# A change to a kernel

A Trainium2 kernel in raw Bass for eight cores. Each change is traced through the code before it is run; then its result is given, and at the end why.

## The inputs

From the reference program:

~~~python
kernel_name = 'mk_seq_postln_d1_jaxref_2048_6e146e'
def setup_inputs(seed: int = 0):
    np.random.seed(seed)
    _w = jnp.asarray
    def _L0_attn_setup():
        import math
        import jax, jax.numpy as jnp
        import numpy as np
        NUM_HEADS = 16
        HEAD_DIM = 128
        key = jax.random.key(seed)
        k_x, k_q, k_k, k_v, k_o = jax.random.split(key, 5)
        H = 2048
        x = jax.random.normal(k_x, (4, 4096, H), dtype=jnp.float32)
        Wq = jax.random.normal(k_q, (H, H), dtype=jnp.float32) * 0.02
        Wk = jax.random.normal(k_k, (H, H), dtype=jnp.float32) * 0.02
        Wv = jax.random.normal(k_v, (H, H), dtype=jnp.float32) * 0.02
        Wo = jax.random.normal(k_o, (H, H), dtype=jnp.float32) * 0.02
        return {'x': x, 'Wq': Wq, 'Wk': Wk, 'Wv': Wv, 'Wo': Wo}
    _L0_attn_in = _L0_attn_setup()
    def _L0_ffn_setup():
        import jax, jax.numpy as jnp
        import numpy as np
        B, S, D_IN, D_OUT, E, R = (4, 2048, 2048, 2048, 8, 16)
        SCALING = 32.0 / 16.0
        key = jax.random.key(seed)
        ks = jax.random.split(key, 7)
        return {'x': jax.random.normal(ks[0], (B, S, D_IN), jnp.float32), 'base_w': jax.random.normal(ks[1], (D_OUT, D_IN), jnp.float32) * 0.02, 'base_b': jax.random.normal(ks[2], (D_OUT,), jnp.float32) * 0.02, 'router_w': jax.random.normal(ks[3], (E, D_IN), jnp.float32) * 0.02, 'router_b': jax.random.normal(ks[4], (E,), jnp.float32) * 0.02, 'lora_A': jax.random.normal(ks[5], (E, D_IN, R), jnp.float32) * 0.02, 'lora_B': jax.random.normal(ks[6], (E, R, D_OUT), jnp.float32) * 0.02}
    _L0_ffn_in = _L0_ffn_setup()
    _d = {
        "L0_attn_x": _L0_attn_in["x"],
        "L0_attn_Wq": _L0_attn_in["Wq"],
        "L0_attn_Wk": _L0_attn_in["Wk"],
        "L0_attn_Wv": _L0_attn_in["Wv"],
        "L0_attn_Wo": _L0_attn_in["Wo"],
        "L0_ffn_base_w": _L0_ffn_in["base_w"],
        "L0_ffn_base_b": _L0_ffn_in["base_b"],
        "L0_ffn_router_w": _L0_ffn_in["router_w"],
        "L0_ffn_router_b": _L0_ffn_in["router_b"],
        "L0_ffn_lora_A": _L0_ffn_in["lora_A"],
        "L0_ffn_lora_B": _L0_ffn_in["lora_B"],
    }
    _x0 = _d["L0_attn_x"]
    _d["L0_attn_x"] = jax.random.normal(jax.random.fold_in(jax.random.key(seed), 1), (1, 8192, 2048), dtype=_x0.dtype)
    del _x0
    return _d
~~~

## The kernel

This version passes the check below. Parts that the changes do not touch are left out, as marked.

~~~python
import math
import contextlib
import numpy as np
import concourse.bass as bass
import concourse.mybir as mybir
from concourse.bass_utils import run_bass_kernel_spmd
F32 = mybir.dt.float32
F32R = mybir.dt.float32r
AF = mybir.ActivationFunctionType
ALU = mybir.AluOpType
AX = mybir.AxisListType
D = 2048
NTOK = 1024
NH = 16
SCALE = 1.0 / math.sqrt(128.0)
NEG_BIG = -1e30
EPS = 1e-5
MQ, MK, MV, MO, MF = range(5)
P1, P2, P5, P6, P3, P7, P4 = range(7)
NPH = 14
NPAIR = 5 * NPH * 4
FIRST_ROWS_EARLY = [(P1, 0), (P1, 1), (P2, 0), (P2, 1), (P5, 0), (P6, 0), (P4, 0), (P5, 1),
                    (P6, 1), (P3, 0), (P3, 1), (P4, 1), (P7, 0), (P7, 1)]
LAST_ROWS_EARLY = [(P1, 0), (P1, 1), (P2, 0), (P2, 1), (P5, 0), (P6, 0), (P4, 0), (P5, 1),
                   (P6, 1), (P4, 1), (P7, 0), (P7, 1), (P3, 0), (P3, 1)]
ORDER = {MQ: FIRST_ROWS_EARLY, MK: FIRST_ROWS_EARLY, MV: FIRST_ROWS_EARLY,
         MO: LAST_ROWS_EARLY, MF: LAST_ROWS_EARLY}
RING = {P1: (0, 0), P2: (1, 0), P5: (0, 1), P6: (1, 1), P4: (1, 0), P3: (1, 1), P7: (1, 1)}
TRAW = {P5: (0, 0), P7: (0, 1)}
SUMMED = (P5, P6, P4, P7)
SHARED = (P1, P2, P3, P7)
BESIDE = {}
for b in range(16):
    BESIDE.setdefault((MV, b // 2), []).append((4 + 6 * (b % 2), 2 * (b % 2), "score", b))
for b, (m, ph, u) in enumerate(
        [(MV, 11, 11), (MV, 12, 4), (MV, 12, 7), (MV, 12, 9), (MV, 12, 11),
         (MV, 13, 4), (MV, 13, 7), (MV, 13, 9),
         (MO, 0, 11), (MO, 1, 4), (MO, 1, 7), (MO, 1, 9), (MO, 1, 11),
         (MO, 2, 4), (MO, 2, 7), (MO, 2, 9)]):
    BESIDE.setdefault((m, ph), []).append((u, 2 if u in (7, 11) else 0, "av", b))
for k, (m, ph, u) in enumerate(
        [(MO, 13, 4), (MO, 13, 7), (MO, 13, 9), (MO, 13, 11),
         (MF, 0, 4), (MF, 0, 6), (MF, 0, 8), (MF, 0, 10),
         (MF, 1, 4), (MF, 1, 6), (MF, 1, 8), (MF, 1, 10),
         (MF, 2, 4), (MF, 2, 6), (MF, 2, 8), (MF, 2, 10)]):
    BESIDE.setdefault((m, ph), []).append((u, 2 if m == MO and u in (7, 11) else 0, "lt", k))
for n, (ph, u, bk) in enumerate([(0, 7, 2), (0, 9, 3), (0, 11, 2), (0, 13, 3),
                                 (4, 7, 0), (4, 9, 2), (4, 11, 1), (5, 7, 0)]):
# ... lines 49 to 53 left out
WIDTH = {"score": 2, "av": 2, "lt": 2, "lra": 1, "gt": 1}
LT_OF = [(n, 0) for n in range(4)] + [(n, 1) for n in range(4)] + [
    (n, j) for n in range(4, 8) for j in range(2)]
SM_AT = {}
for b in range(8):
    SM_AT[(MV * NPH + b // 2) * 4 + (2 if b % 2 == 0 else 4)] = b
for b, (m, ph, s) in enumerate([(MV, 9, 0), (MV, 9, 2), (MV, 10, 0), (MV, 10, 2),
                                (MO, 0, 0), (MO, 0, 2), (MO, 1, 0), (MO, 1, 2)]):
    SM_AT[(m * NPH + ph) * 4 + s] = 8 + b
SUMS_AT = {}
for n, (m, ph, s) in enumerate([(MO, 12, 1), (MO, 12, 2), (MO, 12, 3), (MO, 13, 0),
                                (MF, 0, 1), (MF, 0, 2), (MF, 1, 0), (MF, 1, 1),
                                (MF, 12, 1), (MF, 12, 2), (MF, 12, 3), (MF, 13, 0)]):
    SUMS_AT[(m * NPH + ph) * 4 + s] = n
NROUND = 8
def build_nc():
    nc = bass.Bass("TRN2", target_bir_lowering=False, dynamic_dma_scratch_size=1024)
    def din(name, shape):
        return nc.dram_tensor(name, shape, F32, kind="ExternalInput").ap()
# ... lines 73 to 81 left out
    d_out = nc.dram_tensor("out", [NTOK, D], F32, kind="ExternalOutput").ap()
    d_qk = [nc.dram_tensor(n, [4, 128, NTOK * 4], F32, kind="Internal").ap()
            for n in ("q_rows", "k_rows")]
    d_v = nc.dram_tensor("v_rows", [NTOK, D], F32, kind="Internal").ap()
    def prod(f):
        return ORDER[f // NPH][f % NPH][0]
    def cols(f):
        return ORDER[f // NPH][f % NPH][1]
    def has_eye(w):
        f, s = w // 4, w % 4
        return (f >= MF * NPH and prod(f) in (P1, P5, P6, P3, P7) and s // 2 == cols(f))
# ... lines 93 to 105 left out
        if not (prod(f) in SHARED and cols(f) == 1):
# ... lines 107 to 110 left out
    def s_first(x):
        return groups[x // 4] * 4 + x % 4
    def s_last(x):
        return s_first(x) + (4 if prod(groups[x // 4]) in SHARED else 0)
    def s_group(m, pi, q=0):
        return 4 * group_of[m * NPH + ORDER[m].index((pi, q))]
# ... lines 117 to 124 left out
    for m in range(5):
        o = m * NPH * 4
        for p in range(4):
            for k, t in (("s1", {MQ: 8, MO: 12, MF: 12}.get(m, 4)),
# ... lines 129 to 131 left out
                sum_at.setdefault(o + t + p, []).append((k, m, p))
    def evicted_dve(f):
        return (f // NPH) * 24 + 2 * max(0, f % NPH - 1)
    def zones(m):
        return (0, 1, 2, 3) if m < MV else (0, 1, 2, 2) if m == MV else (0, 3, 2, 1)
    def stored(m, ph):
        if m > MV:
            return []
        za, zb, zc, zd = zones(m)
        return {P2: [(zc, 0, 0)], P3: [(zd, 0, 1)], P7: [(zb, 1, 1), (za, 1, 0)]}.get(
            ORDER[m][ph][0], [])
    def stores_before(z, q, m, ph=0):
        return sum(zz == z and ORDER[mm][pp][1] == q
                   for mm in range(m + 1) for pp in range(NPH) if (mm, pp) < (m, ph) and mm <= MV
                   for zz, _, _ in stored(mm, pp))
    def out_count(kind, m, ph):
        return sum(k == kind for key in BESIDE if key <= (m, ph) for _, _, k, _ in BESIDE[key])
    OUT = {"score": "sc_out", "av": "av_out", "lt": "lt_out", "lra": "lra_out", "gt": "gt_out"}
    with contextlib.ExitStack() as ctx:
        def sbuf(name, cols):
            return ctx.enter_context(nc.sbuf_tensor(name, [128, cols], F32))
        XR = sbuf("XR", 4 * 4096)
        SR = sbuf("SR", 4 * 2048)
        AC = sbuf("AC", 4 * 4096)
        WH = sbuf("WH", 2 * 2048)
        WR = sbuf("WR", 4 * 1024)
        TW = sbuf("TW", 4 * 1024)
        MISC = sbuf("MISC", 3328)
        I128 = sbuf("I128", 128)
        MSK = sbuf("MSK", 32)
        RB = sbuf("RB", 8)
        EPSV = sbuf("EPSV", 1)
        ST = sbuf("ST", 48)
        SUMS = sbuf("SUMS", 8)
        NEGMU = sbuf("NEGMU", 8)
        SSQ = sbuf("SSQ", 8)
        STD = sbuf("STD", 8)
        RSTD = sbuf("RSTD", 8)
        GS = sbuf("GS", 160)
        PS = ctx.enter_context(nc.psum_tensor("PS", [128, 4096], F32))
        def xq(m, i, j, p=None):
            b = ((1 - i if m == MF else i) * 2 + j) * 4096
            return XR[:, b:b + 4096] if p is None else XR[:, b + p * 1024:b + (p + 1) * 1024]
        QT, KT, QS = MISC[:, 0:1024], MISC[:, 1024:2048], MISC[:, 2048:3072]
        VT = [MISC[:, 0:1024], MISC[:, 1024:2048]]
        BD = MISC[:, 2048:3072]
        AT = AC[:, 3 * 4096:4 * 4096]
        SC = [AT[:, b * 256:(b + 1) * 256] for b in range(16)]
        PT = [MISC[:, 3072:3328]] + SC[:15]
        XT = [(MISC, TW, TW, MISC, TW, TW, TW, TW)[n][:, o:o + 2048]
              for n, o in enumerate((0, 0, 2048, 0, 0, 2048, 0, 2048))]
        LARW = MISC[:, 0:2176]
        LGM = MISC[:, 2176:2720]
        MIDT = [MISC[:, 2720:3232], MISC[:, 0:512]]
        LB_L0 = AC[:, 4096:4096 + 1024]
        LB_L1E = AC[:, 4096 + 1024:4096 + 2048]
        LB_L1 = xq(MF, 0, 0)[:, 0:1024]
        BIAS = xq(MF, 0, 0)[:, 1024:3072]
        JUNK = xq(MF, 1, 0)[:, 0:2048]
        names = (["w_sum", "w_hi", "w_lo", "s1_sum", "s2_sum", "s4_sum", "s3_sum", "s_hi",
                  "s_lo", "mm", "ev_act", "ev_dve", "x12", "x21", "x22", "const_ld",
                  "set_up", "q_ld", "k_ld", "q_arr", "score", "sc_out", "sm_sub", "sm_exp",
                  "at_out", "av_mm", "av_out", "bd_zero", "bd_fill", "ln_sum", "ln_std",
                  "ln_nrm", "lt_mm", "lt_out", "la_ld", "la_diff", "lra_mm", "lra_out",
                  "g_dd", "g_exp", "g_mid", "gt_mm", "gt_out", "lb0_ld", "lb1e_ld", "lb1_ld",
                  "lb_diff", "bias_ld"]
                 + [f"x11_{p}" for p in range(4)] + [f"raw{k}" for k in range(4)]
                 + [f"traw{k}" for k in range(4)] + [f"xt{n}" for n in range(8)]
                 + [f"pst{z}{q}" for z in range(4) for q in range(2)]
                 + ["vt0", "vt1"] + [f"out{k}" for k in range(8)])
        S = {n: ctx.enter_context(nc.semaphore(n)) for n in names}
        block = ctx.enter_context(nc.Block())
        def slot(x, low):
            b = (x % 4) * 2048 + low * 1024
            return SR[:, b:b + 1024]
        def wslot(w, low):
            b = (w % 2) * 2048 + low * 1024
            return WH[:, b:b + 1024]
        def ring(w):
            return WR[:, (w % 4) * 1024:(w % 4 + 1) * 1024]
        def tsum(w):
            return TW[:, (w % 4) * 1024:(w % 4 + 1) * 1024]
        def w_source(w):
            return tsum(w) if prod(w // 4) in SUMMED else ring(w)
        def acc(z, q, h=None):
            b = z * 4096 + q * 2048
            return AC[:, b:b + 2048] if h is None else AC[:, b + h * 1024:b + (h + 1) * 1024]
        def rows(n):
            z = 2 * (n // 4 % 2)
            return (AC[:, z * 4096:(z + 2) * 4096]
                    .rearrange("p (a b e) -> p a b e", a=4, b=4)[:, :, n % 4, :])
        def first_token(n):
            return (512, 0, 0, 512)[n // 4] + n % 4 * 128
        def bank(b, n=1):
            return PS[:, b * 512:(b + n) * 512]
        def s_source(x):
            f, p = groups[x // 4], x % 4
            i, j = {P1: (0, 0), P2: (0, 1), P5: (1, 0), P6: (0, 0),
                    P3: (0, 1), P7: (1, 0), P4: (1, 1)}[prod(f)]
            return xq(f // NPH, i, j, p)
        @block.sync
        def _(sync):
            def load_weights(w):
                f, s = w // 4, w % 4
                m, q, pi = f // NPH, cols(f), prod(f)
                if w >= 4:
                    if prod(f - 1) in SUMMED:
                        sync.wait_ge(S["w_sum"], pre[w - 4])
                    else:
                        sync.wait_ge(S["w_lo"], w - 3)
                sync.dma_start(out=ring(w), in_=d_w[m][RING[pi][0], RING[pi][1], q, s]
                               ).then_inc(S[f"raw{w % 4}"], 16)
                if pi in TRAW:
                    if t_last[w] is not None:
                        sync.wait_ge(S["w_lo"], t_last[w] + 1)
                    if m == MF and pi == P5 and q == 0:
                        sync.wait_ge(S["ln_std"], 8)
                    sync.dma_start(out=tsum(w), in_=d_w[m][TRAW[pi][0], TRAW[pi][1], q, s]
                                   ).then_inc(S[f"traw{w % 4}"], 16)
            def store_quadrants(m, ph):
                q = ORDER[m][ph][1]
                for z, i, l in stored(m, ph):
                    sync.wait_ge(S["ev_dve"], evicted_dve(m * NPH + ph))
                    if m < MV:
                        dst = d_qk[m][l * 2 + q][:, i * 2048:(i + 1) * 2048]
# ... lines 257 to 263 left out
            def load_x(i, j, p, sem):
                sync.dma_start(out=xq(MQ, i, j, p), in_=d_x[i * 2 + j][:, p * 1024:(p + 1) * 1024]
                               ).then_inc(S[sem], 16)
            def quadrants_stored(m, i):
                for ph in range(NPH):
                    q = ORDER[m][ph][1]
                    for z, ii, _ in stored(m, ph):
                        if ii == i:
                            sync.wait_ge(S[f"pst{z}{q}"], 16 * stores_before(z, q, m, ph + 1))
            def load_q(b):
                if b:
                    sync.wait_ge(S["q_arr"], b)
                if b % 8 == 0:
                    quadrants_stored(MQ, b // 8)
                sync.dma_start(out=QT.rearrange("p (g t) -> p g t", g=4),
                               in_=d_qk[MQ][:, :, b * 256:(b + 1) * 256]
                               .rearrange("g p t -> p g t")).then_inc(S["q_ld"], 16)
            def load_k(b):
                if b:
                    sync.wait_ge(S["score"], b)
                if b % 8 == 0:
                    quadrants_stored(MK, b // 8)
                sync.dma_start(out=KT.rearrange("p (g t) -> p g t", g=4),
                               in_=d_qk[MK][:, :, b * 256:(b + 1) * 256]
                               .rearrange("g p t -> p g t")).then_inc(S["k_ld"], 16)
            def load_v(b):
                if b >= 2:
                    sync.wait_ge(S["av_mm"], b - 1)
                else:
                    sync.wait_ge(S["score"], 16)
                if b % 8 < 2:
                    quadrants_stored(MV, b // 8)
                sync.dma_start(out=VT[b % 2].rearrange("p (u d) -> p u d", u=8),
                               in_=d_v[b * 64:(b + 1) * 64, :].rearrange(
                                   "(u t) (g d) -> (t g) u d", u=8, g=16),
                               ).then_inc(S[f"vt{b % 2}"], 16)
            def load_xrows(n):
                if n in (1, 2):
                    sync.wait_ge(S["w_lo"], (MO * NPH + 12) * 4)
                if n == 0:
                    sync.wait_ge(S["av_mm"], 16)
                if n >= 3:
                    sync.wait_ge(S["ln_std"], {3: 1, 4: 2, 5: 3, 6: 5, 7: 6}[n])
                sync.dma_start(out=XT[n], in_=d_xr[first_token(n):first_token(n) + 128, :]
                               ).then_inc(S[f"xt{n}"], 16)
            def store_rows(n):
                sync.wait_ge(S["ln_nrm"], n + 1)
                sync.dma_start(out=d_out[first_token(n):first_token(n) + 128, :].rearrange(
                    "p (a e) -> p a e", a=4), in_=rows(n)).then_inc(S[f"out{n - 8}"], 16)
            for w in range(4):
                load_weights(w)
                load_x(0, 0, w, f"x11_{w}")
            for t in range(NPAIR):
# ... lines 317 to 366 left out
                if m == MO and (ph, s) == (13, 2):
                    sync.wait_ge(S["ln_std"], 4)
                    sync.dma_start(out=LARW, in_=d_larw[:]).then_inc(S["la_ld"], 16)
                if m == MF and (ph, s) == (1, 1):
                    sync.wait_ge(S["lt_mm"], 8)
                    sync.dma_start(out=LB_L0, in_=d_lb[:, 0:1024]).then_inc(S["lb0_ld"], 16)
                    sync.dma_start(out=LB_L1E, in_=d_lb[:, 1024:2048]).then_inc(S["lb1e_ld"], 16)
                if m == MF and (ph, s) == (9, 3):
                    sync.wait_ge(S["s3_sum"], (MF + 1) * 4)
                    sync.wait_ge(S["s_lo"], s_group(MF, P6, 1) + 4)
                    sync.dma_start(out=LB_L1, in_=d_lb[:, 1024:2048]).then_inc(S["lb1_ld"], 16)
                    sync.dma_start(out=BIAS, in_=d_bb[:]).then_inc(S["bias_ld"], 16)
                if m == MF and ph == 13 and s >= 1:
                    store_rows(8 + s - 1)
            for n in range(11, 16):
                store_rows(n)
            for n in range(8):
                sync.wait_ge(S[f"out{n}"], 16)
        @block.tensor
        def _(pe):
            def unit(m, t, j, first, last):
                f = t // 4
                x = 4 * group_of[f] + t % 4
                out = bank(4 * (f % 2) + j)
                for c in range(2):
                    sh = slot(x, 0)[:, c * 512:(c + 1) * 512].bitcast(F32R)
                    sl = slot(x, 1)[:, c * 512:(c + 1) * 512].bitcast(F32R)
                    wh = wslot(t, 0)[:, c * 512:(c + 1) * 512].bitcast(F32R)
                    wl = wslot(t, 1)[:, c * 512:(c + 1) * 512].bitcast(F32R)
                    jj = slice(j * 128, (j + 1) * 128)
                    if m < MV:
                        trio = ((wh[:, jj], sh), (wh[:, jj], sl), (wl[:, jj], sh))
                    else:
                        trio = ((sh[:, jj], wh), (sh[:, jj], wl), (sl[:, jj], wh))
                    for n, (stat, mov) in enumerate(trio):
                        inst = pe.matmul(out, stat, mov, start=(first and c == 0 and n == 0),
                                         stop=(last and c == 1 and n == 2))
                return inst
            def scores(b, bk):
                pe.wait_ge(S["q_arr"], b + 1)
                pe.wait_ge(S["k_ld"], 16 * (b + 1))
                kv = KT.rearrange("p (g t h) -> p t g h", g=4, h=4)
                for u in range(8):
                    inst = pe.matmul(PS[:, bk * 512 + u * 128:bk * 512 + (u + 1) * 128],
                                     QS[:, u * 128:(u + 1) * 128], kv[:, 8 * u:8 * u + 8],
                                     start=(u % 4 == 0), stop=(u % 4 == 3))
                inst.then_inc(S["score"], 1)
            def attend(b, bk):
                pe.wait_ge(S[f"vt{b % 2}"], 16 * (b // 2 + 1))
                pe.wait_ge(S["bd_fill"], b + 1)
                for u in range(8):
                    inst = pe.matmul(PS[:, bk * 512 + u * 128:bk * 512 + (u + 1) * 128],
                                     VT[b % 2][:, u * 128:(u + 1) * 128],
                                     BD[:, u * 128:(u + 1) * 128],
                                     start=(u % 4 == 0), stop=(u % 4 == 3))
                inst.then_inc(S["av_mm"], 1)
            def to_features(k, bk):
                n, j = LT_OF[k]
                pe.wait_ge(S["ln_nrm"], n + 1)
                pe.wait_ge(S["const_ld"], 48)
                for kc in range(8):
                    a, e = (8 * j + kc) // 4, kc % 4
                    inst = pe.matmul(PS[:, bk * 512 + kc * 128:bk * 512 + (kc + 1) * 128],
                                     rows(n)[:, a, e * 128:(e + 1) * 128], I128[:],
                                     is_transpose=True, start=(e == 0), stop=(e == 3))
                inst.then_inc(S["lt_mm"], 1)
# ... lines 433 to 446 left out
            def mid_transposed(i, bk):
                pe.wait_ge(S["g_mid"], i + 1)
                for tb in range(4):
                    inst = pe.matmul(bank(bk)[:, tb * 128:(tb + 1) * 128],
                                     LGM[:, tb * 136:tb * 136 + 128], I128[:],
                                     is_transpose=True, start=(tb == 0), stop=(tb == 3))
                inst.then_inc(S["gt_mm"], 1)
            def low_rank_out(f):
                pi, q = prod(f), cols(f)
                mid = MIDT[0] if pi in (P2, P3) else MIDT[1]
                pe.wait_ge(S["gt_out"], 1 if pi in (P2, P3) else 2)
                if pi == P2:
                    pe.wait_ge(S["lb0_ld"], 16)
                    lb = LB_L0
                elif pi == P4:
                    pe.wait_ge(S["lb_diff"], 1)
                    lb = LB_L0
                else:
                    pe.wait_ge(S["lb1_ld"], 16)
                    lb = LB_L1
                for tb in range(4):
                    inst = pe.matmul(bank(4 * (f % 2) + tb), mid[:, tb * 128:(tb + 1) * 128],
                                     lb[:, q * 512:(q + 1) * 512], start=False, stop=True)
                return inst
            def beside(m, ph, u):
                for k, (uu, bk, kind, n) in enumerate(BESIDE.get((m, ph), ())):
                    if uu != u:
                        continue
                    f = m * NPH + ph - 1
                    if prod(f) == P1:
                        pe.wait_ge(S["ev_act"], (f // NPH) * 2 + cols(f) + 1)
                    else:
                        pe.wait_ge(S["ev_dve"],
                                   evicted_dve(f)
                                   - (1 if bk + WIDTH[kind] <= 2 and f >= MV * NPH else 0))
                    for _, bk0, kind0, n0 in BESIDE[m, ph][:k]:
                        if bk0 < bk + WIDTH[kind] and bk < bk0 + WIDTH[kind0]:
                            pe.wait_ge(S[OUT[kind0]], n0 + 1)
                    at = 4 * (1 - ph % 2) + bk
                    {"score": scores, "av": attend, "lt": to_features, "lra": low_rank_in,
                     "gt": mid_transposed}[kind](n, at)
            for t in range(NPAIR):
                f, s = t // 4, t % 4
                m, ph = f // NPH, f % NPH
                if s == 0 and f >= 2:
                    if prod(f - 2) == P1:
                        pe.wait_ge(S["ev_act"], ((f - 2) // NPH) * 2 + cols(f - 2) + 1)
                    else:
                        pe.wait_ge(S["ev_dve"], evicted_dve(f - 2))
                    for kind in OUT:
                        n = out_count(kind, (f - 1) // NPH, (f - 1) % NPH)
                        if n:
                            pe.wait_ge(S[OUT[kind]], n)
                pe.wait_ge(S["w_lo"], t + 1)
                pe.wait_ge(S["s_lo"], 4 * group_of[f] + s + 1)
                lora = m == MF and prod(f) in (P2, P3, P7, P4)
                for j in range(4):
                    inst = unit(m, t, j, s == 0, s == 3 and not lora)
                    if j < 3:
                        beside(m, ph, s * 4 + j)
                if lora and s == 3:
                    inst = low_rank_out(f)
                inst.then_inc(S["mm"], 1)
                beside(m, ph, s * 4 + 3)
        @block.scalar
        def _(act):
            def weight_high(w):
                if prod(w // 4) in SUMMED or has_eye(w):
                    act.wait_ge(S["w_sum"], pre[w])
                else:
                    act.wait_ge(S[f"raw{w % 4}"], 16 * (w // 4 + 1))
                if w >= 2:
                    act.wait_ge(S["mm"], w - 1)
                act.copy(out=wslot(w, 0).bitcast(F32R), in_=w_source(w)).then_inc(S["w_hi"], 1)
            def split_high(x):
                f, p = groups[x // 4], x % 4
                m, pi = f // NPH, prod(f)
                if pi == P1:
                    if m <= MV:
                        act.wait_ge(S[f"x11_{p}"], 16 * (m + 1))
# ... lines 527 to 544 left out
            def keep_first(f):
# ... lines 546 to 557 left out
                else:
                    act.copy(out=acc(z, q), in_=src).then_inc(S["ev_act"], 1)
            def arrange_q(b):
                act.wait_ge(S["q_ld"], 16 * (b + 1))
                if b:
                    act.wait_ge(S["score"], b)
                act.copy(out=QS.rearrange("p (t g h) -> p g t h", g=4, h=4),
                         in_=QT.rearrange("p (g t h) -> p g t h", g=4, h=4),
                         ).then_inc(S["q_arr"], 1)
            def take_scores(b, bk):
                act.wait_ge(S["score"], b + 1)
                s3 = SC[b].rearrange("p (u c) -> p u c", u=8)
                p3 = bank(bk, 2).rearrange("p (u c) -> p u c", u=8)
                for d in range(4):
                    r = slice(32 * d, 32 * d + 32)
                    inst = act.copy(out=s3[r], in_=p3[r, :, 32 * d:32 * d + 32])
                inst.then_inc(S["sc_out"], 1)
            def exponential(b):
                act.wait_ge(S["sm_sub"], b + 1)
                act.activation(out=SC[b], in_=SC[b], func=AF.Exp,
                               scale=SCALE).then_inc(S["sm_exp"], 1)
            def take_attended(b, bk):
                act.wait_ge(S["av_mm"], b + 1)
                if b == 0:
                    act.wait_ge(S["s3_sum"], (MV + 1) * 4)
                    act.wait_ge(S["s_lo"], s_group(MV, P3) + 4)
                if b == 8:
                    act.wait_ge(S["s_lo"], s_group(MV, P7) + 4)
                i, o = b // 8, (b % 8) * 64
                act.copy(out=XR[:, i * 8192:(i + 1) * 8192].rearrange(
                             "p (h t) -> p h t", h=16)[:, :, o:o + 64],
                         in_=bank(bk, 2).rearrange("p (t h) -> p h t", h=16),
                         ).then_inc(S["av_out"], 1)
            def deviations(n):
                act.wait_ge(S["ln_sum"], n + 1)
                c = n % 8
                junk = XT[n] if n < 8 else JUNK
                act.activation(out=junk.rearrange("p (a e) -> p a e", a=4), in_=rows(n),
                               func=AF.Square, bias=NEGMU[:, c:c + 1],
                               accum_out=SSQ[:, c:c + 1])
                act.drain()
                act.activation(out=STD[:, c:c + 1], in_=SSQ[:, c:c + 1], func=AF.Sqrt,
                               scale=1.0 / D, bias=EPSV[:]).then_inc(S["ln_std"], 1)
            def take_features(k, bk):
                n, j = LT_OF[k]
                act.wait_ge(S["lt_mm"], k + 1)
                if k == 0:
                    act.wait_ge(S["s_lo"], s_group(MO, P7) + 4)
                if k == 8:
                    act.wait_ge(S["s_lo"], s_group(MO, P3) + 4)
                tb, o = n % 4, (8192 if n < 4 else 0) + j * 4096
                act.copy(out=XR[:, o:o + 4096].rearrange(
                             "p (k t) -> p k t", k=8)[:, :, tb * 128:(tb + 1) * 128],
                         in_=bank(bk, 2).rearrange("p (k t) -> p k t", k=8),
                         ).then_inc(S["lt_out"], 1)
            def take_low_rank(n, bk):
                act.wait_ge(S["lra_mm"], n + 1)
                if n == 4:
                    act.wait_ge(S["gt_mm"], 1)
                tb = n % 4
                act.copy(out=LGM[:, tb * 136:(tb + 1) * 136],
                         in_=bank(bk)[:, 0:136]).then_inc(S["lra_out"], 1)
            def gate_exponential(i):
                act.wait_ge(S["g_dd"], i + 1)
                act.activation(out=GS[:, 140:144], in_=GS[:, 136:140],
                               func=AF.Exp).then_inc(S["g_exp"], 1)
            def take_mid(i, bk):
                act.wait_ge(S["gt_mm"], i + 1)
                act.copy(out=MIDT[i], in_=bank(bk)).then_inc(S["gt_out"], 1)
            act.wait_ge(S["set_up"], 1)
            for t in range(-1, NPAIR):
# ... lines 629 to 642 left out
                if t - 1 in SUMS_AT:
                    deviations(SUMS_AT[t - 1])
                for u, bk, kind, n in BESIDE.get((m, ph), ()):
                    if (u + 2) // 4 == s:
# ... lines 647 to 649 left out
                for x in s_at.get(t, ()):
                    if late:
                        split_high(x)
                if m == MK and (ph, s) == (13, 3):
                    arrange_q(0)
                if m == MV and ph < 8 and s in (1, 3) and 2 * ph + (s + 1) // 2 < 16:
                    arrange_q(2 * ph + (s + 1) // 2)
                if m == MF and (ph, s) in ((1, 2), (6, 0)):
                    gate_exponential(0 if ph == 1 else 1)
            for n in range(12, 16):
                deviations(n)
        @block.gpsimd
        def _(pool):
            pool.wait_ge(S["score"], 16)
            pool.memset(BD, 0.0).then_inc(S["bd_zero"], 1)
            pool.wait_ge(S["bd_zero"], 1)
            for b in range(16):
                pool.wait_ge(S["at_out"], b + 1)
                if b:
                    pool.wait_ge(S["av_mm"], b)
                a3 = PT[b].rearrange("p (u c) -> p u c", u=8)
                b3 = BD.rearrange("p (u c) -> p u c", u=8)
                for d in range(4):
                    r = slice(32 * d, 32 * d + 32)
                    inst = pool.tensor_copy(out=b3[r, :, 32 * d:32 * d + 32], in_=a3[r])
                inst.then_inc(S["bd_fill"], 1)
        @block.vector
        def _(dve):
            def weight_sum(w):
                f, s = w // 4, w % 4
                pi = prod(f)
                if not (pi in SUMMED or has_eye(w)):
                    return
                dve.wait_ge(S[f"raw{w % 4}"], 16 * (w // 4 + 1))
                if pi in TRAW:
                    dve.wait_ge(S[f"traw{w % 4}"], 16 * t_loads[w])
                inst = None
                if has_eye(w):
                    blk = tsum(w) if pi == P5 else ring(w)
                    o = (2 * s % 4) * 128
                    for c in range(2):
                        dg = blk[:, c * 640 + o:c * 640 + o + 128]
                        inst = dve.tensor_tensor(dg, dg, I128[:], op=ALU.add)
                    if pi in SUMMED:
                        dve.drain()
                if pi in SUMMED:
                    inst = dve.tensor_tensor(tsum(w), ring(w), tsum(w), op=ALU.subtract)
                inst.then_inc(S["w_sum"], 1)
            def weight_low(w):
                dve.wait_ge(S["w_hi"], w + 1)
                dve.tensor_sub(wslot(w, 1).bitcast(F32R), w_source(w),
                               wslot(w, 0).bitcast(F32R)).then_inc(S["w_lo"], 1)
            def evict(f, h):
                m, q, pi = f // NPH, cols(f), prod(f)
                za, zb, zc, zd = zones(m)
                if m < MV:
                    ps = bank(4 * (f % 2), 4).rearrange(
                        "p (h t) -> p t h", h=4)[:, h * 256:(h + 1) * 256, :]
                else:
                    ps = bank(4 * (f % 2) + 2 * h, 2)
                def add(to, of):
                    a, b = acc(to, q, h), acc(of, q, h)
                    if m < MV:
                        a = a.rearrange("p (t h) -> p t h", h=4)
                        b = b.rearrange("p (t h) -> p t h", h=4)
                    return dve.tensor_tensor(a, ps, b, op=ALU.add)
                def free(z):
                    n = stores_before(z, q, m, f % NPH)
                    if n:
                        dve.wait_ge(S[f"pst{z}{q}"], 16 * n)
                    if m == MO and z == zb:
                        dve.wait_ge(S["bd_fill"], 16)
                    if m == MF:
                        dve.wait_ge(S["lt_mm"], 16)
                dve.wait_ge(S["mm"], 4 * (f + 1))
                if pi == P2:
                    dve.wait_ge(S["ev_act"], 2 * m + q + 1)
                    free(zc)
                    inst = add(zc, za)
                elif pi == P5:
                    free(zb)
                    inst = add(zb, za)
                elif pi == P6:
                    add(zb, zb)
                    inst = add(za, za)
                elif pi == P4:
                    inst = add(za, za)
                elif pi == P3:
                    if m <= MV:
                        free(zd)
                    inst = add(zd if m <= MV else zb, zb)
                else:
                    if m > MV:
                        free(zd)
                    add(zb if m <= MV else zd, zb)
                    inst = add(za, za)
                inst.then_inc(S["ev_dve"], 1)
            def sum_of(k, m, p):
                if k == "s1":
# ... lines 749 to 773 left out
            def split_low(x):
                dve.wait_ge(S["s_hi"], x + 1)
                dve.tensor_sub(slot(x, 1).bitcast(F32R), s_source(x),
                               slot(x, 0).bitcast(F32R)).then_inc(S["s_lo"], 1)
            def softmax_in(b):
                s3 = SC[b].rearrange("p (u c) -> p u c", u=8)
                mx = ST[:, 0:8]
                dve.wait_ge(S["sc_out"], b + 1)
                dve.tensor_tensor(s3, s3, MSK[:].unsqueeze(1).broadcast_to((128, 8, 32)),
                                  op=ALU.add)
                dve.drain()
                dve.reduce_max(mx, s3, axis=AX.X)
                dve.drain()
                dve.tensor_tensor(s3, s3, mx.unsqueeze(2).broadcast_to((128, 8, 32)),
                                  op=ALU.subtract).then_inc(S["sm_sub"], 1)
            def softmax_out(b):
                s3 = SC[b].rearrange("p (u c) -> p u c", u=8)
                sm, rc = ST[:, 16:24], ST[:, 32:40]
                dve.wait_ge(S["sm_exp"], b + 1)
                dve.reduce_sum(sm, s3, axis=AX.X)
                dve.drain()
                dve.reciprocal(rc, sm)
                dve.drain()
                dve.tensor_tensor(s3, s3, rc.unsqueeze(2).broadcast_to((128, 8, 32)),
                                  op=ALU.mult)
                dve.drain()
                dve.transpose(PT[b], SC[b]).then_inc(S["at_out"], 1)
            def row_sums(n):
                m, c = (MO if n < 8 else MF), n % 8
                if n < 8:
                    add = XT[n]
                    dve.wait_ge(S[f"xt{n}"], 16)
                else:
                    add = BIAS
                    dve.wait_ge(S["bias_ld"], 16)
                r = rows(n)
                dve.wait_ge(S["ev_dve"], evicted_dve(m * NPH + (11, 13)[n // 4 % 2]))
                dve.scalar_tensor_tensor(r, r, 1.0, add.rearrange("p (a e) -> p a e", a=4),
                                         op0=ALU.mult, op1=ALU.add,
                                         accum_out=SUMS[:, c:c + 1])
                dve.drain()
                dve.tensor_scalar(NEGMU[:, c:c + 1], SUMS[:, c:c + 1], -1.0 / D, None,
                                  op0=ALU.mult).then_inc(S["ln_sum"], 1)
            def normalise(n):
                c = n % 8
                r = rows(n)
                dve.wait_ge(S["ln_std"], n + 1)
                dve.reciprocal(RSTD[:, c:c + 1], STD[:, c:c + 1])
                dve.drain()
                dve.tensor_scalar(r, r, NEGMU[:, c:c + 1], RSTD[:, c:c + 1], op0=ALU.add,
                                  op1=ALU.mult).then_inc(S["ln_nrm"], 1)
            def g4(a):
                return GS[:, a:a + 32].rearrange("p (b e) -> p b e", b=4)
            def wide(v):
                return v.unsqueeze(2).broadcast_to((128, 4, 8))
            def gates_in(i):
                lg, eq1, l2, eq2 = g4(0), g4(32), g4(64), g4(96)
                m1, m2 = GS[:, 128:132], GS[:, 132:136]
                dve.wait_ge(S["lra_out"], 4 * i + 4)
                dve.tensor_tensor(lg, LGM.rearrange("p (b e) -> p b e", b=4)[:, :, 128:136],
                                  RB[:].unsqueeze(1).broadcast_to((128, 4, 8)), op=ALU.add)
                dve.drain()
                dve.reduce_max(m1, lg, axis=AX.X)
# ... lines 837 to 843 left out
                dve.tensor_tensor(GS[:, 136:140], m2, m1,
                                  op=ALU.subtract).then_inc(S["g_dd"], 1)
                dve.tensor_tensor(eq2, lg, wide(m2), op=ALU.is_equal)
            def gates_out(i):
# ... lines 848 to 852 left out
                dve.drain()
                dve.reciprocal(w1, den)
                dve.drain()
                dve.tensor_scalar(w1, w1, 2.0, None, op0=ALU.mult)
                dve.drain()
                dve.tensor_tensor(w2, e2, w1, op=ALU.mult)
                dve.tensor_tensor(eq1, eq1, wide(w1), op=ALU.mult)
                dve.drain()
                dve.tensor_tensor(eq2, eq2, wide(w2), op=ALU.mult)
                dve.drain()
                dve.tensor_tensor(l2, eq1, eq2, op=ALU.add)
                dve.drain()
                mid = LGM.rearrange("p (b e) -> p b e", b=4)[:, :, 0:128].rearrange(
                    "p b (e r) -> p b e r", r=16)
                dve.tensor_tensor(mid, mid, l2.unsqueeze(3).broadcast_to((128, 4, 8, 16)),
                                  op=ALU.mult).then_inc(S["g_mid"], 1)
            dve.memset(EPSV[:], EPS).then_inc(S["set_up"], 1)
            for t in range(-2, NPAIR + 2):
                f, s = t // 4, t % 4
                m, ph = f // NPH, f % NPH
                if t + 2 < NPAIR:
                    weight_sum(t + 2)
                if 0 <= t + 1 < NPAIR:
                    weight_low(t + 1)
                if t >= 4 and s < 2 and prod(f - 1) != P1:
                    if (m, ph) in ((MV, 0), (MV, 11), (MO, 0)):
                        for h in range(2 - 2 * s):
                            evict(f - 1, h)
                    else:
                        evict(f - 1, s)
                for key in sum_at.get(t, ()):
                    sum_of(*key)
                for x in s_at.get(t, ()):
                    split_low(x)
# ... lines 887 to 892 left out
                if t in SUMS_AT:
                    row_sums(SUMS_AT[t])
                if t - 1 in SUMS_AT:
                    normalise(SUMS_AT[t - 1])
                if m == MF and (ph, s) in ((1, 1), (5, 3)):
                    gates_in(0 if ph == 1 else 1)
                if m == MF and (ph, s) in ((1, 3), (6, 0)):
                    gates_out(0 if ph == 1 else 1)
                if m == MF and (ph, s) == (2, 2):
                    dve.wait_ge(S["lra_mm"], 4)
                    dve.tensor_tensor(LARW[:, 1088:2176], LARW[:, 1088:2176], LARW[:, 0:1088],
                                      op=ALU.subtract).then_inc(S["la_diff"], 1)
                if m == MF and (ph, s) == (4, 2):
                    dve.wait_ge(S["mm"], (MF * NPH + 4) * 4)
                    dve.wait_ge(S["lb1e_ld"], 16)
                    dve.tensor_tensor(LB_L0, LB_L0, LB_L1E,
                                      op=ALU.subtract).then_inc(S["lb_diff"], 1)
            for n in range(12, 16):
                row_sums(n)
            for n in range(12, 16):
                normalise(n)
    return nc
def _tiled_weight(w):
    wt = np.asarray(w, np.float32).T
    return np.ascontiguousarray(
        wt.reshape(2, 4, 2, 128, 2, 2, 512).transpose(0, 4, 5, 1, 3, 2, 6)
        .reshape(2, 2, 2, 4, 128, 1024))
def _prep_inputs(L0_attn_x, L0_attn_Wq, L0_attn_Wk, L0_attn_Wv, L0_attn_Wo,
                 L0_ffn_base_w, L0_ffn_base_b, L0_ffn_router_w, L0_ffn_router_b,
                 L0_ffn_lora_A, L0_ffn_lora_B, n_cores):
# ... lines 923 to 951 left out
def kernel(**inputs):
    n_cores = 8
    nc = build_nc()
    in_maps = _prep_inputs(n_cores=n_cores, **inputs)
    res = run_bass_kernel_spmd(nc, in_maps, core_ids=list(range(n_cores)))
    out = np.concatenate([r["out"] for r in res.results], axis=0)
    return out.reshape(1, n_cores * NTOK, D)
~~~

## The check

Each version is built for the chip and then run in the instruction-level simulator with its race detector on. The run must end, and the outputs must be finite and agree with the reference within bounds. A version can fail by a data race, a semaphore race, a deadlock, NaN or inf, wrong values, a read of memory that it has not written, or a refusal by the build. The simulator fills memory that was never written with NaN and refuses most reads of bytes that still belong to an earlier tile. The race detector takes semaphore waits and drains, with what follows from them, as order. Queue order serves between TensorE's matmuls and transposes, except in the row-tile case below; on another engine it does not order a compute instruction's write after an earlier compute instruction's read, whatever the distance. It also counts as data races, when nothing orders them, two engines on one PSUM bank and 32-partition quadrant, reads included; two matmuls from different row tiles of one tiling mode into one bank and quadrant; and two Pool instructions in which different Q7 cores both read or both write the same 16 partitions, the cores being counted from each operand's start partition. A wait on an engine's compute instruction covers its earlier compute instructions. Most reads of SBUF or PSUM bytes last written under another tensor's name are refused, padding included.

## Change 1, to the kernel above

~~~diff
--- before.py
+++ after.py
@@ -168,6 +168,7 @@
         STD = sbuf("STD", 8)
         RSTD = sbuf("RSTD", 8)
         GS = sbuf("GS", 160)
+        LASTS = sbuf("LASTS", 24)
         PS = ctx.enter_context(nc.psum_tensor("PS", [128, 4096], F32))
         def xq(m, i, j, p=None):
             b = ((1 - i if m == MF else i) * 2 + j) * 4096
@@ -194,7 +195,7 @@
                   "at_out", "av_mm", "av_out", "bd_zero", "bd_fill", "ln_sum", "ln_std",
                   "ln_nrm", "lt_mm", "lt_out", "la_ld", "la_diff", "lra_mm", "lra_out",
                   "g_dd", "g_exp", "g_mid", "gt_mm", "gt_out", "lb0_ld", "lb1e_ld", "lb1_ld",
-                  "lb_diff", "bias_ld"]
+                  "lb_diff", "bias_ld", "last_mm", "part_sum", "last_sum", "last_dev"]
                  + [f"x11_{p}" for p in range(4)] + [f"raw{k}" for k in range(4)]
                  + [f"traw{k}" for k in range(4)] + [f"xt{n}" for n in range(8)]
                  + [f"pst{z}{q}" for z in range(4) for q in range(2)]
@@ -378,10 +379,16 @@
                     sync.dma_start(out=BIAS, in_=d_bb[:]).then_inc(S["bias_ld"], 16)
                 if m == MF and ph == 13 and s >= 1:
                     store_rows(8 + s - 1)
-            for n in range(11, 16):
-                store_rows(n)
+            store_rows(11)
+            for n in range(12, 16):
+                for a in (0, 2):
+                    sync.wait_ge(S["ln_nrm"], 12 + 2 * (n - 12) + a // 2 + 1)
+                    sync.dma_start(out=d_out[first_token(n):first_token(n) + 128,
+                                             a * 512:(a + 2) * 512].rearrange(
+                        "p (a e) -> p a e", a=2), in_=rows(n)[:, a:a + 2, :]
+                        ).then_inc(S[f"out{n - 8}"], 16)
             for n in range(8):
-                sync.wait_ge(S[f"out{n}"], 16)
+                sync.wait_ge(S[f"out{n}"], 16 if n < 4 else 32)
         @block.tensor
         def _(pe):
             def unit(m, t, j, first, last):
@@ -466,7 +473,8 @@
                     lb = LB_L1
                 for tb in range(4):
                     inst = pe.matmul(bank(4 * (f % 2) + tb), mid[:, tb * 128:(tb + 1) * 128],
-                                     lb[:, q * 512:(q + 1) * 512], start=False, stop=True)
+                                     lb[:, q * 512:(q + 1) * 512], start=False,
+                                     stop=f < 5 * NPH - 1)
                 return inst
             def beside(m, ph, u):
                 for k, (uu, bk, kind, n) in enumerate(BESIDE.get((m, ph), ())):
@@ -500,14 +508,22 @@
                 pe.wait_ge(S["w_lo"], t + 1)
                 pe.wait_ge(S["s_lo"], 4 * group_of[f] + s + 1)
                 lora = m == MF and prod(f) in (P2, P3, P7, P4)
+                if f == 5 * NPH - 1 and s >= 2:
+                    continue
                 for j in range(4):
                     inst = unit(m, t, j, s == 0, s == 3 and not lora)
                     if j < 3:
                         beside(m, ph, s * 4 + j)
-                if lora and s == 3:
+                if lora and s == (1 if f == 5 * NPH - 1 else 3):
                     inst = low_rank_out(f)
                 inst.then_inc(S["mm"], 1)
                 beside(m, ph, s * 4 + 3)
+            for j, t in ((0, NPAIR - 2), (1, NPAIR - 2), (0, NPAIR - 1), (1, NPAIR - 1),
+                         (2, NPAIR - 2), (2, NPAIR - 1), (3, NPAIR - 2), (3, NPAIR - 1)):
+                pe.wait_ge(S["w_lo"], t + 1)
+                inst = unit(MF, t, j, False, t == NPAIR - 1)
+                if t == NPAIR - 1:
+                    inst.then_inc(S["last_mm"], 1)
         @block.scalar
         def _(act):
             def weight_high(w):
@@ -598,6 +614,22 @@
                 act.drain()
                 act.activation(out=STD[:, c:c + 1], in_=SSQ[:, c:c + 1], func=AF.Sqrt,
                                scale=1.0 / D, bias=EPSV[:]).then_inc(S["ln_std"], 1)
+            def part_squares(n):
+                act.wait_ge(S["part_sum"], n - 11)
+                c = n % 8
+                act.activation(out=JUNK[:, 0:1536].rearrange("p (a e) -> p a e", a=3),
+                               in_=rows(n)[:, 0:3, :], func=AF.Square, bias=NEGMU[:, c:c + 1],
+                               accum_out=SSQ[:, c:c + 1]).then_inc(S["ln_std"], 1)
+            def last_deviations(n):
+                c, i = n % 8, n - 12
+                act.wait_ge(S["last_sum"], 2 * i + 1)
+                act.activation(out=JUNK[:, 1536:2048], in_=rows(n)[:, 3, :], func=AF.Square,
+                               bias=NEGMU[:, c:c + 1], accum_out=LASTS[:, 4 + i:5 + i])
+                act.drain()
+                act.wait_ge(S["last_sum"], 2 * i + 2)
+                act.activation(out=STD[:, c:c + 1], in_=LASTS[:, 4 + i:5 + i], func=AF.Sqrt,
+                               scale=1.0 / D, bias=LASTS[:, 8 + i:9 + i]
+                               ).then_inc(S["last_dev"], 1)
             def take_features(k, bk):
                 n, j = LT_OF[k]
                 act.wait_ge(S["lt_mm"], k + 1)
@@ -656,8 +688,11 @@
                     arrange_q(2 * ph + (s + 1) // 2)
                 if m == MF and (ph, s) in ((1, 2), (6, 0)):
                     gate_exponential(0 if ph == 1 else 1)
+                if m == MF and ph == 13 and s >= 2:
+                    for n in range(12 if s == 2 else 13, 13 if s == 2 else 16):
+                        part_squares(n)
             for n in range(12, 16):
-                deviations(n)
+                last_deviations(n)
         @block.gpsimd
         def _(pool):
             pool.wait_ge(S["score"], 16)
@@ -814,6 +849,45 @@
                 dve.drain()
                 dve.tensor_scalar(NEGMU[:, c:c + 1], SUMS[:, c:c + 1], -1.0 / D, None,
                                   op0=ALU.mult).then_inc(S["ln_sum"], 1)
+            def part_sums(n):
+                c = n % 8
+                r = rows(n)[:, 0:3, :]
+                dve.wait_ge(S["ev_dve"], evicted_dve(MF * NPH + 12))
+                dve.scalar_tensor_tensor(r, r, 1.0, BIAS[:, 0:1536].rearrange(
+                    "p (a e) -> p a e", a=3), op0=ALU.mult, op1=ALU.add,
+                    accum_out=SUMS[:, c:c + 1])
+                dve.drain()
+                dve.tensor_scalar(NEGMU[:, c:c + 1], SUMS[:, c:c + 1], -1.0 / 1536, None,
+                                  op0=ALU.mult).then_inc(S["part_sum"], 1)
+            def last_sums(n):
+                c, i = n % 8, n - 12
+                r = rows(n)[:, 3, :]
+                dve.wait_ge(S["last_mm"], i + 1)
+                dve.scalar_tensor_tensor(r, bank(4 + i), 1.0, r, op0=ALU.mult, op1=ALU.add,
+                                         accum_out=LASTS[:, i:i + 1]).then_inc(S["last_sum"], 1)
+                dve.drain()
+                dve.wait_ge(S["ln_std"], n + 1)
+                mu, d, nd = (LASTS[:, k + i:k + i + 1] for k in (12, 16, 20))
+                off = LASTS[:, 8 + i:9 + i]
+                dve.tensor_scalar(mu, SUMS[:, c:c + 1], LASTS[:, i:i + 1], -1.0 / D,
+                                  op0=ALU.add, op1=ALU.mult)
+                dve.tensor_scalar(off, SSQ[:, c:c + 1], 1.0 / D, EPS, op0=ALU.mult,
+                                  op1=ALU.add)
+                dve.drain()
+                dve.tensor_tensor(d, mu, NEGMU[:, c:c + 1], op=ALU.subtract)
+                dve.tensor_tensor(nd, NEGMU[:, c:c + 1], mu, op=ALU.subtract)
+                dve.drain()
+                dve.scalar_tensor_tensor(off, d, nd, off, op0=ALU.mult,
+                                         op1=ALU.add).then_inc(S["last_sum"], 1)
+            def last_normalise(n):
+                c, i = n % 8, n - 12
+                dve.wait_ge(S["last_dev"], i + 1)
+                dve.reciprocal(RSTD[:, c:c + 1], STD[:, c:c + 1])
+                dve.drain()
+                for a in (0, 2):
+                    r = rows(n)[:, a:a + 2, :]
+                    dve.tensor_scalar(r, r, LASTS[:, 12 + i:13 + i], RSTD[:, c:c + 1],
+                                      op0=ALU.add, op1=ALU.mult).then_inc(S["ln_nrm"], 1)
             def normalise(n):
                 c = n % 8
                 r = rows(n)
@@ -867,14 +941,14 @@
                 dve.tensor_tensor(mid, mid, l2.unsqueeze(3).broadcast_to((128, 4, 8, 16)),
                                   op=ALU.mult).then_inc(S["g_mid"], 1)
             dve.memset(EPSV[:], EPS).then_inc(S["set_up"], 1)
-            for t in range(-2, NPAIR + 2):
+            for t in range(-2, NPAIR):
                 f, s = t // 4, t % 4
                 m, ph = f // NPH, f % NPH
                 if t + 2 < NPAIR:
                     weight_sum(t + 2)
                 if 0 <= t + 1 < NPAIR:
                     weight_low(t + 1)
-                if t >= 4 and s < 2 and prod(f - 1) != P1:
+                if t >= 4 and s < 2 and prod(f - 1) != P1 and t < NPAIR:
                     if (m, ph) in ((MV, 0), (MV, 11), (MO, 0)):
                         for h in range(2 - 2 * s):
                             evict(f - 1, h)
@@ -907,10 +981,20 @@
                     dve.wait_ge(S["lb1e_ld"], 16)
                     dve.tensor_tensor(LB_L0, LB_L0, LB_L1E,
                                       op=ALU.subtract).then_inc(S["lb_diff"], 1)
-            for n in range(12, 16):
-                row_sums(n)
-            for n in range(12, 16):
-                normalise(n)
+                if (m, ph, s) == (MF, 11, 3):
+                    dve.wait_ge(S["bias_ld"], 16)
+                    u4 = acc(3, 1).rearrange("p (b e) -> p b e", b=4)
+                    dve.wait_ge(S["ev_dve"], evicted_dve(MF * NPH + 8))
+                    dve.tensor_tensor(u4, u4, BIAS[:, 1536:2048].unsqueeze(1)
+                                      .broadcast_to((128, 4, 512)), op=ALU.add)
+                if m == MF and ph == 13 and s >= 1:
+                    for n in {1: (12,), 2: (13, 14), 3: (15,)}[s]:
+                        part_sums(n)
+            for ns in ((12, 13), (14,), (15,)):
+                for n in ns:
+                    last_sums(n)
+                for n in ns:
+                    last_normalise(n)
     return nc
 def _tiled_weight(w):
     wt = np.asarray(w, np.float32).T
~~~

### Trace

1. Diff in order.
- `LASTS`: 24 fp32 columns of SBUF. Four new semaphores: `last_mm`, `part_sum`, `last_sum`, `last_dev`.
- Sync: rows 12 to 15 are stored in two halves each; the final wait is 32 for `out4` to `out7`.
- PE: phase 69 (f=69) skips s=2,3 in the loop, runs `low_rank_out` at s=1, then an extra loop runs t=278,279 in bank order 4,5,4,5,6,6,7,7.
- ACT: `part_squares` (three column blocks), `last_deviations` (fourth block, std).
- DVE: `part_sums`, `last_sums`, `last_normalise`. The loop ends at NPAIR, so `evict(69)` is gone. At (MF,11,3), `u4 = acc(3,1)` gets BIAS[1536:2048] added in place.

2. Space. Columns: 16384+8192+16384+4096+4096+4096+3328 = 56576. The small tensors add 128+32+8+1+48+40+160 = 417, and `LASTS` adds 24, giving 57017, or 228068 bytes. 224 KiB is 229376; less the requested scratch of 1024 that is 228352. It fits, by less than 284 bytes.

3. Does the tail deadlock? `mm` gets 278 increments (t=0..277). `weight_high(279)` needs `mm` ≥ 278, which t=277 supplies; `weight_high(278)` needs 277. The weight slots for 278 and 279 are the two halves of `WH`, both live until the tail. `weight_low(279)` runs at DVE t=278, so `w_lo` reaches 280. The tail's waits of 279 and 280 are met.

4. ACT and DVE counts. `deviations(11)` runs at ACT t=277 and brings `ln_std` to 12. `part_squares(12)` at t=278 waits `part_sum` ≥ 1, which DVE gives at t=277; 13 to 15 follow at t=279. `last_sums(n)` waits `ln_std` ≥ n+1, up to 16. `last_deviations` needs `last_sum` 2i+1, then 2i+2. DVE runs `last_sums(12)` and `last_sums(13)`, then normalises them: `last_sum` is 4 and `last_dev` reaches 2. `ln_nrm` is 12 plus two for each row; the stores wait 13 to 20. No cycle appears.

5. PSUM in the tail. f=69 is odd, so the banks are 4 to 7. `last_mm`=1 follows bank 4's last matmul, `last_mm`=2 bank 5's. `last_sums(12)` reads bank 4 while PE writes only 5 to 7. Flags: s=0 opens with start and later ones use start=False, so nothing clears partial sums. The bank numbers match i = n-12.

6. Which bytes are a=3 of rows 12 to 15? `rows(n)` starts at z=2, so a=0..3 are acc(2,0), acc(2,1), acc(3,0), acc(3,1). P3 with q=1 in MF adds to zb, with `zones(MF)` = (0,3,2,1), so zb=3: acc(3,1). `last_sums` adds bank 4+i to that block, replacing the lost eviction. `part_sums` waits for phase 12, the P3 q=0 eviction into acc(3,0). The bytes agree.

7. Algebra of the variance. With mu' the partial negative mean, the sum of squares over 2048 about mu', divided by D, less (mu-mu')² gives the variance. `off` holds SSQ/D + EPS - (mu-NEGMU)², and Sqrt adds LASTS[4+i]/D. That is right. Each dependent DVE step there has a drain.

8. Does anything else read acc(3,1) after the bias is added at (MF,11,3)? The MF order has phase 7 = (P5,1), 8 = (P6,1), 11 = (P7,1), 13 = (P3,1). P7 in MF runs `add(zb if m <= MV else zd, zb)`, that is acc(1,1) = ps + acc(3,1). The loop evicts f-1 at s<2, so phase 11 (f=67) is evicted at t=(12,0) and (12,1), after the `u4` line at (11,3). The eviction therefore reads acc(3,1) with the bias in it.

9. Is that read ordered after the `u4` write? `u4` increments no semaphore and no drain follows it at (11,3). DVE then does, at (12,0): `weight_sum` of (12,2), which returns at once (P3 is not SUMMED, and s//2=1 differs from q=0); `weight_low` of (12,1); then `evict(67,0)`.

10. Could a wait close it indirectly?
- `evict` waits `mm` ≥ 272, PE's increment at (11,3), which rests on `w_lo` for (11,3), issued by DVE at (11,2), before `u4`.
- `weight_low` of (12,1) waits `w_hi`; ACT's copy there waits `w_sum` for (12,1), issued at the top of DVE's t=(11,3), before `u4`, and `mm` up to (11,3).
- `free(zd)` waits `lt_mm` 16, long past.
- The first DVE increment after `u4` is `w_lo` for (12,1), which only PE at (12,1) awaits, and its later `mm` is not waited on here.

No wait reaches `u4`. The left-out DVE lines lie, in an iteration, after the evictions and before `u4`, so they are not between the two. The Trainium skill says that on VectorE the pipeline flush does not make a same-engine read-after-write safe, and that a semaphore is treated as needed. It also reports that one intervening op removed the stale read in measurement; the check, however, takes only waits and drains as order. The overlap is AC columns 14336 to 15360, written by `u4` and read by `evict(67,0)`.

11. Values, even if ordered: acc(1,1) is a=3 of rows 8 to 11, where `row_sums` adds the whole of BIAS again. Those 512 columns for half the tokens get the bias twice, about 0.02 in size before normalisation. That is a second fault, perhaps within or perhaps beyond the bounds.

12. Another place: `part_squares(13)`, (14), (15) write JUNK[:, 0:1536] on ACT one after another with no drain; `part_sum` comes from DVE and does not order ACT's writes. This write-after-write is another possible report, later than step 9's.

13. Ranking. The unordered read of acc(3,1) at (12,0) holds on every schedule and comes before any output comparison. The doubled bias would show only at the end. The forecast is a data race on AC between the new bias addition and the P7 eviction, with wrong values as the alternative if the detector lets the pair go.

Verdict before the run: it fails with a data race (chance of passing: 5 in 100).

### Result

The version failed with a data race.

~~~text
RaceCondition: Single-core race (core 0)
READ(AC) without proper synchronization with prior op WRITE(AC) which is DVE instruction #1077, but this READ is only synchronized with DVE instructions through #1074.
Prior Instruction I-13422 : DVE TensorTensor out=[dt.float32@AC_set+14336:[[16384, 128], [1, 2048]]] in=[dt.float32@AC_set+14336:[[16384, 128], [1, 2048]], dt.float32@XR_set+10752:[[16384, 128], [0, 4], [1, 512]]] op=AluOpType.add 
Current Instruction I-13428 : DVE TensorTensor out=[dt.float32@AC_set+6144:[[16384, 128], [1, 1024]]] in=[dt.float32@PS_set+2048:[[4096, 128], [1, 1024]], dt.float32@AC_set+14336:[[16384, 128], [1, 1024]]] op=AluOpType.add 
~~~

## Trying a fix

Steps 8 to 11 found it: #1077 is the `u4` addition at AC 14336, I-13428 `evict(67, 0)`, ordered only through #1074. Adding the bias after both P7 evictions, behind their `ev_dve` count, also cures step 11's doubling. Step 12's undrained JUNK writes get a drain.

~~~diff
--- before.py
+++ after.py
@@ -617,4 +617,5 @@
             def part_squares(n):
                 act.wait_ge(S["part_sum"], n - 11)
+                act.drain()
                 c = n % 8
                 act.activation(out=JUNK[:, 0:1536].rearrange("p (a e) -> p a e", a=3),
@@ -982,8 +983,8 @@
                     dve.tensor_tensor(LB_L0, LB_L0, LB_L1E,
                                       op=ALU.subtract).then_inc(S["lb_diff"], 1)
-                if (m, ph, s) == (MF, 11, 3):
+                if (m, ph, s) == (MF, 12, 1):
                     dve.wait_ge(S["bias_ld"], 16)
                     u4 = acc(3, 1).rearrange("p (b e) -> p b e", b=4)
-                    dve.wait_ge(S["ev_dve"], evicted_dve(MF * NPH + 8))
+                    dve.wait_ge(S["ev_dve"], evicted_dve(MF * NPH + 11))
                     dve.tensor_tensor(u4, u4, BIAS[:, 1536:2048].unsqueeze(1)
                                       .broadcast_to((128, 4, 512)), op=ALU.add)
~~~

At (12, 1) both halves of `evict(67)` have been issued, and the `ev_dve` wait orders their reads of acc(3, 1) before `u4`. Drains in `part_sums` then order `u4` before `last_sums`. Rows 8 to 11 get the bias once. No semaphore count or SBUF total changes, and the wait is met by earlier DVE work. The remaining risk is an unseen fault in the new tail or in the left-out lines. Chance of passing: 85 in 100.

The patched version passed the check.

The pass confirms that nothing in the patched version breaks the check; it was not run on a chip. The patch cures both the unordered read and the doubled bias. `row_sums(8)`, just before `u4`, already waits for the same `ev_dve` count, so that wait is a repeat. The drain in `part_squares` was not tested alone.

## Why change 1 failed

The rule comes from the check: on one DVE queue only waits and drains order a read after a write. Between `u4` and the P7 eviction there was no drain, and none of the waits there (`w_hi`, `mm`, those of `free(zd)`) covered `u4`. In the earlier passing kernel no such bias write stood before this read: BIAS was added by `row_sums`, behind its own `ev_dve` wait.

On a chip, the skill says the VectorE pipeline flush does not make a read-after-write safe, though one intervening op removed staleness in measurement, and `weight_low` intervenes here. In either case the placement is wrong: a fresh read puts the bias into `acc(1, 1)`, and `row_sums(8)` to `row_sums(11)` add BIAS again. That arithmetic follows from the code; not run.

The trace in hindsight. Steps 8 to 10 decided it. Step 10 has one false claim: the `w_lo` increment for (12,1) "which only PE at (12,1) awaits". `load_weights(277)` also waits for it: w - 3 = 274, since `prod(68)` is P3, not in SUMMED. The conclusion stands, because that wait does not order the eviction.

Step 11's doubled bias is absent from the patched version, which adds to `acc(3, 1)` after phase 11 has read it; its effect on the check alone was not run. Step 12's unordered JUNK writes are closed there by the `act.drain()` in `part_squares`; whether the detector would have reported them was not run.

To carry over. When an in-place update of an accumulator zone is moved early, list every later instruction that reads that zone, and check both that the updated value is wanted there and that a wait or drain orders the read, even on the same VectorE queue.
